# A change to a kernel

A Trainium2 kernel in raw Bass. Each change is traced through the code before it is run; then its result is given, and at the end why.

## The inputs

From the reference program:

~~~python
kernel_name = 'mk_flamingo_gated_d1_seqx_r4_bb9a1c'
~~~

The reference program's inputs, by name, type and shape:

~~~text
x: float32 [4, 1024, 256]
ctx_1024: float32 [4, 154, 256]
mask_BxS2_bk0: bool [4, 154]
g_xattn: float32 [1]
g_ffn: float32 [1]
L0_xattn_rms_scale: float32 [256]
L0_xattn_q_w: float32 [4, 256, 64]
L0_xattn_kv_w: float32 [2, 1, 256, 64]
L0_xattn_out_w: float32 [4, 64, 256]
L0_ffn_W1: float32 [1024, 256]
L0_ffn_b1: float32 [1024]
L0_ffn_W2: float32 [256, 1024]
L0_ffn_b2: float32 [256]
~~~

## The kernel

This version passes the check below. Parts that the changes do not touch are left out, as marked.

~~~python
from contextlib import ExitStack
import numpy as np
import concourse.bass as bass
from concourse import mybir
F32 = mybir.dt.float32
F32R = mybir.dt.float32r
U8 = mybir.dt.uint8
ALU = mybir.AluOpType
ACT = mybir.ActivationFunctionType
AX = mybir.AxisListType
P = 128
LN_EPS = 1e-5
# ... lines 13 to 15 left out
def flamingo_block(nc, x, ctx_main, ctx_tail, mask, gates, rms_scale, wq, wk, wv, wo, w1t, b1, w2t, b2,
                   rope_q_cos, rope_q_sin, rope_k_cos, rope_k_sin, ident, out):
    B, T, D = x.shape
    H = wo.shape[1]
    C = wo.shape[0]
    S = mask.shape[1]
    F = w1t.shape[1]
    KD = D // P
    NT = 4
    GT = NT * P
    NG = B * T // GT
    NF = F // P
    TAIL = S - P
    TP = 32
    HP = H // 2
    CT = B + 1
    assert H * TP == P and B * TP == P and 2 * C == P and NG == 2 * B and KD == 2
    x_g = x.rearrange("b (h t p) d -> (b h) p t d", h=2, t=NT)
    out_g = out.rearrange("b (h t p) d -> (b h) p t d", h=2, t=NT)
    with ExitStack() as ctx:
        def sb(name, shape, dt=F32):
            return ctx.enter_context(nc.sbuf_tensor(name, shape, dt))
        def sem(name):
            return ctx.enter_context(nc.semaphore(name))
        ident_sb = sb("ident_sb", [P, P])
# ... lines 41 to 43 left out
        gate = sb("gate", [P, 2])
# ... lines 45 to 48 left out
        scale_raw = sb("scale_raw", [P, KD])
        scale1 = sb("scale1", [P, KD])
        wq_hi = sb("wq_hi", [P, KD, H * C], F32R)
        wq_lo = sb("wq_lo", [P, KD, H * C], F32R)
        wkv_raw = sb("wkv_raw", [P, KD, 3, C])
        wkv_s = sb("wkv_s", [P, KD, 3, C])
        wo_raw = sb("wo_raw", [P, H, D])
        w_tern = [sb("w1_tern", [P, KD * F], F32R), sb("w2_tern", [P, NF * D], F32R)]
# ... lines 57 to 59 left out
        b1_sb = sb("b1_sb", [P, NF])
        b2_gated = sb("b2_gated", [P, D])
        mask_u8 = sb("mask_u8", [P, B, S], U8)
        mask_bias = sb("mask_bias", [P, B, S])
        mask_now = sb("mask_now", [P, S])
# ... lines 65 to 72 left out
        vw_hi = sb("vw_hi", [P, B, H + 1, D], F32R)
        vw_lo = sb("vw_lo", [P, B, H + 1, D], F32R)
        x_sb = [sb(f"x_sb{p}", [P, NT, D]) for p in range(2)]
        bn1 = sb("bn1", [P, NT, 6])
        mv1 = sb("mv1", [P, NT, 2])
        ve1 = sb("ve1", [P, NT])
        r1 = sb("r1", [P, NT])
        xn = sb("xn", [P, NT, D])
        xnT_hi = sb("xnT_hi", [P, KD, GT], F32R)
        xnT_lo = sb("xnT_lo", [P, KD, GT], F32R)
        q_cos = [sb(f"q_cos{j}", [P, D]) for j in range(2)]
        q_sin = [sb(f"q_sin{j}", [P, D]) for j in range(2)]
        qT_hi = [sb(f"qT_hi{j}", [P, HP, P], F32R) for j in range(2)]
        qT_lo = [sb(f"qT_lo{j}", [P, HP, P], F32R) for j in range(2)]
# ... lines 87 to 90 left out
        pT_hi = [sb(f"pT_hi{j}", [P, H + 1, P], F32R) for j in range(2)]
        pT_lo = [sb(f"pT_lo{j}", [P, H + 1, P], F32R) for j in range(2)]
# ... lines 93 to 96 left out
        x1nT_hi = sb("x1nT_hi", [P, KD, GT], F32R)
        x1nT_lo = sb("x1nT_lo", [P, KD, GT], F32R)
        prob = [sb(f"prob{t}", [P, H, S]) for t in range(NT)]
        prob_tail = sb("prob_tail", [P, NT, H, TP])
        x1_both = sb("x1_both", [P, 2 * NT * D])
        x1 = [x1_both[:, NT * D * p:NT * D * (p + 1)].rearrange("p (t d) -> p t d", t=NT) for p in range(2)]
        x1n = xn
        h_all = sb("h_all", [P, 4 * GT])
        h_act = [h_all[:, GT * j:GT * (j + 1)] for j in range(4)]
        hT_hi = sb("hT_hi", [P, NF, GT], F32R)
        hT_lo = sb("hT_lo", [P, NF, GT], F32R)
# ... lines 108 to 113 left out
        w2_raw = sb("w2_raw", [P, NF * D])
        of_x1, of_w2 = Borrow(x1_both), Borrow(w2_raw)
        of_hi = Borrow(hT_hi[:].rearrange("p c t -> p (c t)"))
        of_lo = Borrow(hT_lo[:].rearrange("p c t -> p (c t)"))
        ctx_flat = of_w2.take(CT * D)
        ctx_sb = ctx_flat.rearrange("p (t d) -> p t d", t=CT)
        ctx_nT = ctx_flat.rearrange("p (k s) -> p k s", k=KD)
        k_rot = of_w2.take(CT * P).rearrange("p (t j c) -> p t j c", t=CT, j=2)
        ctx_n = of_x1.take(CT * D).rearrange("p (t d) -> p t d", t=CT)
        b2_raw = of_x1.take(D)
        k_a, k_b = (s_neg[j][:].rearrange("p h s -> p (h s)")[:, 0:CT * C].rearrange("p (t j c) -> p t j c", t=CT, j=2)
                    for j in range(2))
        wq_s = prob[0][:].rearrange("p h s -> p (h s)")[:, 0:KD * H * C].rearrange("p (k n) -> p k n", k=KD)
        wq_raw = of_x1.take(KD * H * C).rearrange("p (k n) -> p k n", k=KD)
# ... lines 128 to 130 left out
        w_abs = of_lo.take(KD * F)
        wo_hi = of_lo.take(H * D).rearrange("p (h d) -> p h d", h=H)
        wo_lo = of_lo.take(H * D).rearrange("p (h d) -> p h d", h=H)
        w_raw = [h_all, w2_raw]
        w_low = x1_both[:, NT * D:]
        def psum(name):
            return [ctx.enter_context(nc.psum_tensor(f"{name}{j}", [P, 512], F32)) for j in range(2)]
        ps_t, ps_m, ps_s, ps_h = psum("ps_t"), psum("ps_m"), psum("ps_s"), psum("ps_h")
        ctx_in, tab_in, wkv_in, wq_in, wo_in, w_in, gate_in, mask_in, b2_in, ident_in, rope_in = (
            sem(n) for n in ("ctx_in", "tab_in", "wkv_in", "wq_in", "wo_in", "w_in", "gate_in", "mask_in",
                             "b2_in", "ident_in", "rope_in"))
        x_in = [sem("x_in0"), sem("x_in1")]
        out_done = [sem("out_done0"), sem("out_done1")]
        const_set, ctx_zeroed, zeros_set, gate_set = (
            sem(n) for n in ("const_set", "ctx_zeroed", "zeros_set", "gate_set"))
        ctx_bn_done, ctx_stats, ctx_ms_done, ctx_rstd, ctx_normed, ctxT_filled, ctxT_copied = (
            sem(n) for n in ("ctx_bn_done", "ctx_stats", "ctx_ms_done", "ctx_rstd", "ctx_normed",
                             "ctxT_filled", "ctxT_copied"))
        scale1_set, wkv_scaled, wq_scaled, wq_hi_set, wq_set, wo_hi_set, wo_set = (
            sem(n) for n in ("scale1_set", "wkv_scaled", "wq_scaled", "wq_hi_set", "wq_set", "wo_hi_set", "wo_set"))
        k_filled, k_products, k_rotated, kT_filled, kk_hi_set, kk_set = (
            sem(n) for n in ("k_filled", "k_products", "k_rotated", "kT_filled", "kk_hi_set", "kk_set"))
        v_filled, v_hi_set, v_set, v_tail_set, vw_filled, vw_hi_set, vw_set = (
            sem(n) for n in ("v_filled", "v_hi_set", "v_set", "v_tail_set", "vw_filled", "vw_hi_set", "vw_set"))
        w_summed, w_total, w_scaled, w_thr_set, w_low_set, w_set, b2_set, mask_f_set, mask_now_set = (
            sem(n) for n in ("w_summed", "w_total", "w_scaled", "w_thr_set", "w_low_set", "w_set", "b2_set",
                             "mask_f_set", "mask_now_set"))
# ... lines 158 to 191 stand in the diff
            step(1, 1, 0)
            with eng.Fori(1, B - 1, 1) as b:
                step(b * 2, 0, b)
                step(b * 2 + 1, 1, b)
            for i in range(NG - 2, NG + 2):
                step(i, i % 2, i // 2)
        VW = [(b, h) for b in range(B) for h in (0, 2, None)]
        vw_banks = [ps_h[0], ps_h[1], ps_s[0], ps_s[1]]
        def vw_slot(dst, b, h):
            if h is None:
                return dst[:, b, H, :], slice(0, D)
            return dst[:, b, h:h + 2, :].rearrange("p a d -> p (a d)"), slice(0, 2 * D)
        def kk_parts(dst, rows, col):
            main = ps_s[0][rows, :].rearrange("p (b s) -> p b s", b=B)
            tails = ps_s[1][rows, 0:P].rearrange("p (b s) -> p b s", b=B)[:, :, 0:TAIL]
            return [(dst[rows, :, col:col + P], main), (dst[rows, :, col + P:col + S], tails)]
        block = ctx.enter_context(nc.Block())
        @block.sync
        def _(sp):
            sp.dma_start(ctx_sb[:, 0:B, :], ctx_main.rearrange("b p d -> p b d")).then_inc(ctx_in, 16)
            sp.wait_ge(ctx_zeroed, 1)
            for b in range(B):
                sp.dma_start(ctx_sb[TP * b:TP * b + TAIL, B, :], ctx_tail[b]).then_inc(ctx_in, 16)
            sp.dma_start(x_sb[0][:], x_g[0]).then_inc(x_in[0], 16)
            sp.dma_start(rq_cos[:], rope_q_cos).then_inc(rope_in, 16)
            sp.dma_start(rq_sin[:], rope_q_sin).then_inc(rope_in, 16)
            sp.dma_start(x_sb[1][:], x_g[1]).then_inc(x_in[1], 16)
            sp.dma_start(b1_sb[:], b1).then_inc(w_in, 16)
            sp.dma_start(w_raw[0][:].rearrange("p (k f) -> p k f", k=KD),
                         w1t.rearrange("(k p) f -> p k f", p=P)).then_inc(w_in, 16)
            sp.wait_ge(v_filled, 2)
            sp.wait_ge(kT_filled, 2)
            sp.dma_start(w_raw[1][:].rearrange("p (k f) -> p k f", k=NF),
                         w2t.rearrange("(k p) d -> p k d", p=P)).then_inc(w_in, 16)
# ... lines 226 to 232 stand in the diff
                    sp.dma_start(x_sb[p][:], x_g[i + 2]).then_inc(x_in[p], 16)
            loop(sp, step, lambda: None)
            for p in range(2):
                sp.wait_ge(out_done[p], 16 * B)
        @block.gpsimd
        def _(pool):
# ... lines 239 to 253 left out
            def rstd(ve, r, var_sem, rstd_sem, i):
                pool.wait_ge(var_sem, i + 1)
                pool.tensor_tensor(r[:], ve[:], neghalf[:, 0:NT], ALU.pow).then_inc(rstd_sem, 1)
            rstd(ve1, r1, ln1_var, ln1_rstd, 0)
            pool.memset(prob_tail[:], 0.0).then_inc(zeros_set, 1)
# ... lines 259 to 268 left out
            def step(i, p, b):
                att, nxt, f1, _ = has(i)
                def add_b2():
                    if f1:
                        pool.wait_ge(x1n_done, i * NT)
                        if isinstance(i, int) and i == 1:
                            pool.wait_ge(b2_set, 1)
                        b2s = b2_gated[:].rearrange("p (a d) -> p a d", a=1).to_broadcast([P, NT, D])
                        pool.tensor_tensor(x1[1 - p], x1[1 - p], b2s, ALU.add).then_inc(y_base, 1)
                if not att:
# ... lines 279 to 285 stand in the diff
                    pool.wait_ge(inv_done, i * NT + (t + 1))
                    inv = p_inv[:, t, :].rearrange("p (h a) -> p h a", a=1)
                    main, tail = prob[t][:, :, 0:P], prob[t][:, :, P:S]
                    pool.tensor_tensor(main, main, inv.to_broadcast([P, H, P]), ALU.mult)
                    pool.tensor_tensor(prob_tail[:, t, :, 0:TAIL], tail, inv.to_broadcast([P, H, TAIL]),
# ... lines 291 to 305 stand in the diff
        def _(act):
            act.dma_start(ident_sb[:], ident).then_inc(ident_in, 16)
            act.dma_start(scale_raw[:], rms_scale).then_inc(wkv_in, 16)
            act.dma_start(wkv_raw[:, :, 0, :], wk.rearrange("(k p) c -> p k c", p=P)).then_inc(wkv_in, 16)
# ... lines 310 to 317 left out
            nc.scalar.activation(gate[:], gate_raw[:], ACT.Tanh).then_inc(gate_set, 1)
            act.wait_ge(wo_in, 32)
            nc.scalar.activation(wo_hi[:], wo_raw[:], ACT.Copy).then_inc(wo_hi_set, 1)
            for k in range(KD):
                act.wait_ge(ctxT_filled, k + 1)
                nc.scalar.activation(ctx_nT[:, k, 0:B * P], ps_s[k][:], ACT.Copy).then_inc(ctxT_copied, 1)
            act.wait_ge(ctxT_filled, 3)
            nc.scalar.activation(ctx_nT[:, :, B * P:], ps_h[0][:, 0:KD * P].rearrange("p (k s) -> p k s", k=KD),
                                 ACT.Copy).then_inc(ctxT_copied, 1)
            def hi_part(n, dst, src):
# ... lines 328 to 334 stand in the diff
                nc.scalar.activation(v_tmp[C:P, cols], ps[C:P], ACT.Copy).then_inc(v_hi_set, 1)
            act.wait_ge(kT_filled, 2)
            act.wait_ge(zeros_set, 3)
            for half in range(2):
                rows = slice(C * half, C * (half + 1))
                for dst, src in kk_parts(kk_hi, rows, S * half):
                    nc.scalar.activation(dst, src, ACT.Copy).then_inc(kk_hi_set, 1)
            for n, (b, h) in enumerate(VW):
                act.wait_ge(vw_filled, n + 1)
                dst, cols = vw_slot(vw_hi, b, h)
                nc.scalar.activation(dst, vw_banks[n % 4][:, cols], ACT.Copy, scale=gate[:, 0:1]).then_inc(vw_hi_set, 1)
            act.wait_ge(w_in, 16 * 3)
            for m in range(2):
                if m:
                    act.wait_ge(w_summed, m)
                nc.scalar.activation(w_abs[:], w_raw[m][:, :], ACT.Abs, accum_out=w_sums[:, m:m + 1]).then_inc(w_summed, 1)
# ... lines 351 to 357 stand in the diff
                        e = nc.scalar.activation(prob[t][:, h, :], s_neg[t % 2][:, h, :], ACT.Exp,
                                                 bias=s_min[t % 2][:, h:h + 1], scale=-1.0,
                                                 accum_out=p_sum[:, t, h:h + 1])
                    e.then_inc(exp_done, 1)
# ... lines 362 to 411 stand in the diff
            dve.wait_ge(ctx_in, 16 * (B + 1))
            for t in range(CT):
                dve.bn_stats(ctx_bn[:, t, :], ctx_sb[:, t, :]).then_inc(ctx_bn_done, 1)
# ... lines 415 to 418 left out
            def sums1(i, p, b):
                dve.wait_ge(x_in[p], b * 16 + 16)
                for t in range(NT):
                    dve.bn_stats(bn1[:, t, :], x_sb[p][:, t, :]).then_inc(bn1_done, 1)
# ... lines 423 to 428 left out
            def variances1(i):
                variances(i, bn1, mv1, ln1_stats, ve1, ln1_var, 1.0 + RMS_EPS, LN_EPS * RMS_EPS)
            def variances2(i):
                variances(i, bn2, mv2, ln2_stats, ve2, ln2_var, 1.0, LN_EPS)
            def norm1(i, p):
                dve.wait_ge(ln1_rstd, i + 1)
                for t in range(NT):
                    dve.tensor_scalar(xn[:, t, :], x_sb[p][:, t, :], mv1[:, t, 0:1], r1[:, t:t + 1],
                                      ALU.subtract, ALU.mult).then_inc(xn_done, 1)
            def lo_part(n, dst, src, hi):
                dve.wait_ge(t_hi, n + 1)
                dve.tensor_tensor(dst, src, hi, ALU.subtract).then_inc(t_lo, 1)
# ... lines 441 to 443 left out
            for k in range(KD):
# ... lines 445 to 449 left out
            sums1(0, 0, 0)
            dve.wait_ge(bn1_done, NT)
            variances1(0)
            dve.wait_ge(wq_in, 16)
            for k in range(KD):
                dve.tensor_scalar(wq_s[:, k], wq_raw[:, k], scale1[:, k:k + 1], None, ALU.mult).then_inc(wq_scaled, 1)
            dve.wait_ge(wq_scaled, KD)
# ... lines 457 to 459 left out
            norm1(0, 0)
            dve.wait_ge(k_filled, 1)
            dve.wait_ge(tab_in, 32)
            kps = ps_h[1][:, 0:CT * C].rearrange("p (t j c) -> p t j c", t=CT, j=2)
# ... lines 464 to 466 left out
                                  ALU.mult).then_inc(k_products, 1)
            dve.wait_ge(k_products, 4)
            for j in range(2):
# ... lines 470 to 476 stand in the diff
            dve.wait_ge(kk_hi_set, 4)
            for half in range(2):
                rows = slice(C * half, C * (half + 1))
                for (dst, src), (hi, _) in zip(kk_parts(kk_lo, rows, S * half), kk_parts(kk_hi, rows, S * half)):
                    dve.tensor_tensor(dst, src, hi, ALU.subtract).then_inc(kk_set, 1)
            dve.wait_ge(mask_in, 16)
            dve.tensor_scalar(mask_bias[:], mask_u8[:], MASK_FILL, -MASK_FILL, ALU.mult, ALU.add).then_inc(mask_f_set, 1)
            dve.wait_ge(gate_set, 1)
            dve.wait_ge(b2_in, 16)
            dve.tensor_scalar(b2_gated[:], b2_raw, gate[:, 1:2], None, ALU.mult).then_inc(b2_set, 1)
            for n, (b, h) in enumerate(VW):
                dve.wait_ge(vw_hi_set, n + 1)
                hi, cols = vw_slot(vw_hi, b, h)
                dve.scalar_tensor_tensor(vw_slot(vw_lo, b, h)[0], vw_banks[n % 4][:, cols], gate[:, 0:1], hi,
# ... lines 491 to 493 left out
            def ternary():
                dve.wait_ge(w_total, 1)
                dve.tensor_scalar(w_scale[:], ps_h[0][:, 0:2], 1.0 / (D * F), 1e-8, ALU.mult,
# ... lines 497 to 501 left out
                for n in range(4):
                    m, cols = n // 2, slice(n % 2 * NT * D, (n % 2 + 1) * NT * D)
# ... lines 504 to 508 left out
                    dve.scalar_tensor_tensor(w_tern[m][:, cols], w_raw[m][:, cols], w_thr[:, 0, m:m + 1], w_low,
                                             ALU.is_gt, ALU.subtract).then_inc(w_set, 1)
            def step(i, p, b):
# ... lines 512 to 520 stand in the diff
                                      q.rearrange("p (a c) -> p a c", a=2 * H), cos, ALU.mult)
                    sin = rq_sin[:, pos].rearrange("p (a j) c -> p a j c", a=1).to_broadcast([P, H, 2, C // 2])
                    dve.tensor_tensor(q_sin[t % 2][:].rearrange("p (h j c) -> p h j c", h=H, j=2)[:, :, ::-1, :],
# ... lines 524 to 531 stand in the diff
                    dve.tensor_tensor(s[:, 0, :], ps_s[0][:, 0:S], mask_now[:], ALU.add).then_inc(s_first, 1)
                    for h in range(1, H):
                        dve.tensor_tensor_reduce(
                            s[:, h, :], ps_s[h // 2][:, S * (h % 2):S * (h % 2 + 1)], mask_now[:],
                            1.0, 3.4e38, ALU.add, ALU.min, least[:, h:h + 1])
                    dve.wait_ge(s_first, i * NT + (t + 1))
                    dve.tensor_reduce(least[:, 0:1], s[:, 0, :], AX.X, ALU.min).then_inc(s_masked, 1)
                def inverse(t):
                    dve.wait_ge(exp_done, i * NT + (t + 1))
                    dve.reciprocal(p_inv[:, t, :], p_sum[:, t, :]).then_inc(inv_done, 1)
# ... lines 542 to 564 stand in the diff
                def split_h(c):
                    if not f1:
# ... lines 567 to 645 stand in the diff
        def _(pe):
            def products(dst, pairs):
                for n, (lhs, rhs) in enumerate(pairs):
                    m = pe.matmul(dst, lhs, rhs, start=(n == 0), stop=(n == len(pairs) - 1))
                return m
            def transposed_tiles(n, dst, src, k):
                if not (isinstance(n, int) and n < 2):
                    pe.wait_ge(t_lo, n - 1)
                for t in range(NT):
                    m = pe.transpose(dst[:, P * t:P * (t + 1)], src[:, t, P * k:P * (k + 1)], ident_sb[:])
                m.then_inc(t_filled, 1)
            pe.wait_ge(ident_in, 16)
            pe.wait_ge(ctx_normed, CT)
            for k in range(KD):
                for t in range(B):
                    m = pe.transpose(ps_s[k][:, P * t:P * (t + 1)], ctx_n[:, t, P * k:P * (k + 1)], ident_sb[:])
                m.then_inc(ctxT_filled, 1)
            for k in range(KD):
                m = pe.transpose(ps_h[0][:, P * k:P * (k + 1)], ctx_n[:, B, P * k:P * (k + 1)], ident_sb[:])
# ... lines 665 to 671 stand in the diff
                m = products(ps_h[1][:, C * t:C * (t + 1)],
                             [(ctx_nT[:, k, P * t:P * (t + 1)], wkv_s[:, k, 0, :]) for k in range(KD)])
            m.then_inc(k_filled, 1)
            for cols, dst in ((slice(0, B * P), ps_m[0][:]), (slice(B * P, CT * P), ps_m[1][:, 0:P])):
                products(dst, [(wkv_s[:, k, 1:3, :].rearrange("p a c -> p (a c)"), ctx_nT[:, k, cols])
                               for k in range(KD)]).then_inc(v_filled, 1)
            pe.wait_ge(k_rotated, 2)
            for t in range(CT):
                dst = ps_s[0][:, P * t:P * (t + 1)] if t < B else ps_s[1][:, 0:P]
                m = pe.transpose(dst, k_rot[:, t].rearrange("p j c -> p (j c)"), ident_sb[:])
# ... lines 682 to 699 left out
            def sum_weights():
                pe.wait_ge(w_summed, 2)
                pe.wait_ge(const_set, 2)
                pe.matmul(ps_h[0][:, 0:2], ones_sb[:], w_sums[:], start=True, stop=True).then_inc(w_total, 1)
# ... lines 704 to 718 stand in the diff
                                   for a, w in ((xnT_hi, wq_hi), (xnT_hi, wq_lo), (xnT_lo, wq_hi))]
                             ).then_inc(m_filled, 1)
# ... lines 721 to 737 stand in the diff
                        m = products(ps_s[a][:, 0:2 * S],
                                     [(qT_hi[t % 2][:, a, :], kk_hi[:, b, :]), (qT_hi[t % 2][:, a, :], kk_lo[:, b, :]),
                                      (qT_lo[t % 2][:, a, :], kk_hi[:, b, :])])
                    m.then_inc(s_filled, 1)
                def p_T(t):
# ... lines 743 to 759 stand in the diff
                                   for a, w in ((hi, vw_hi), (hi, vw_lo), (lo, vw_hi))]).then_inc(m_filled, 1)
                def x1_T():
# ... lines 762 to 773 stand in the diff
                        pe.wait_ge(h_gelu, i * NF + (c - 1 - NF))
                    w = w_tern[0][:].rearrange("p (k f) -> p k f", k=KD)
                    products(ps_h[c % 2][:], [(w[:, k, P * c:P * (c + 1)], a[:, k, :]) for k in range(KD)
                                              for a in (x1nT_hi, x1nT_lo)]).then_inc(h_filled, 1)
                def ffn_out(t):
                    if not y:
                        return
                    if t == 0:
                        pe.wait_ge(h_split, i * NF - NF)
                    w = w_tern[1][:].rearrange("p (c d) -> p c d", c=NF)
# ... lines 784 to 793 stand in the diff
                q_T(1)
                scores(0)
                q(2)
                ffn_out(2)
# ... lines 798 to 825 stand in the diff
def _rotation(positions, half):
    timescale = np.float32(MAX_WAVELENGTH) ** (np.float32(1.0 / half) * np.arange(half, dtype=np.float32))
    angle = positions.astype(np.float32)[..., None] / timescale.astype(np.float32)
    return np.cos(angle).astype(np.float32), np.sin(angle).astype(np.float32)
def kernel(x, ctx_1024, mask_BxS2_bk0, g_xattn, g_ffn, L0_xattn_rms_scale, L0_xattn_q_w, L0_xattn_kv_w,
# ... lines 831 to 835 left out
    B, T, D = x.shape
    S = memory.shape[1]
    H, _, C = q_w.shape
    p, half = np.arange(P), C // 2
    q_cos, q_sin = _rotation(S + p[:, None] + P * np.arange(T // P)[None, :], half)
# ... lines 841 to 843 left out
    tables = {
        "rope_q_cos": q_cos, "rope_q_sin": np.stack([q_sin, -q_sin], 2),
# ... lines 846 to 848 left out
    arrays = {
# ... lines 850 to 853 left out
        "rms_scale": np.asarray(L0_xattn_rms_scale).reshape(D // P, P).T,
        "wq": q_w.transpose(1, 0, 2).reshape(D, H * C),
# ... lines 856 to 863 left out
    args = {name: nc.dram_tensor(f"in_{name}", a.shape, mybir.dt.from_np(a.dtype), kind="ExternalInput").ap()
            for name, a in arrays.items()}
    out = nc.dram_tensor("out_x", x.shape, F32, kind="ExternalOutput").ap()
# ... lines 867 to 869 left out
~~~

## The check

Each version is built for the chip and then run in the instruction-level simulator with its race detector on. The run must end, and the outputs must be finite and agree with the reference within bounds. A version can fail by a data race, a semaphore race, a deadlock, NaN or inf, wrong values, a read of memory that it has not written, or a refusal by the build. The simulator fills memory that was never written with NaN and refuses most reads of bytes that still belong to an earlier tile.

## Change 1, to the kernel above

~~~diff
--- before.py
+++ after.py
@@ -158,34 +158,39 @@
         t_filled, t_hi, t_lo = sem("t_filled"), sem("t_hi"), sem("t_lo")
         m_filled, m_read = sem("m_filled"), sem("m_read")
         s_filled, s_first, s_masked = sem("s_filled"), sem("s_first"), sem("s_masked")
-        h_filled, h_gelu, h_hi, h_split = sem("h_filled"), sem("h_gelu"), sem("h_hi"), sem("h_split")
+        h_filled, h_gelu, h_split = sem("h_filled"), sem("h_gelu"), sem("h_split")
         bn1_done, ln1_stats, ln1_var, ln1_rstd, xn_done = (
             sem(n) for n in ("bn1_done", "ln1_stats", "ln1_var", "ln1_rstd", "xn_done"))
         bn2_done, ln2_stats, ln2_var, ln2_rstd, x1n_done = (
             sem(n) for n in ("bn2_done", "ln2_stats", "ln2_var", "ln2_rstd", "x1n_done"))
         q_roped, exp_done, inv_done, prob_done, y_base = (
             sem(n) for n in ("q_roped", "exp_done", "inv_done", "prob_done", "y_base"))
-        T_SLOT = {"x1n": 0, "q": 2, "p": 6, "xn": 14}
-        def t_use(i, kind, k=0):
-            if isinstance(i, int) and i == NG:
-                return 16 * i - 2 + k
-            return i * 16 + (T_SLOT[kind] + k)
-        def t_bank(kind, k=0):
-            return ps_t[(T_SLOT[kind] + k) % 2]
-        M_SLOT = {"q": (0, 1, 4, 6), "y": (2, 3, 5, 7), "att": (8, 9, 10, 11)}
-        def m_use(i, kind, t):
-            if isinstance(i, int) and i < 2:
-                return 8 * i + {"q": 0, "att": 4}[kind] + t
-            if isinstance(i, int) and i >= NG:
-                return 12 * NG - 8 + 4 * (i - NG) + t
-            return i * 12 + (M_SLOT[kind][t] - 8)
-        def m_bank(i, kind, t):
-            alone = isinstance(i, int) and (i < 2 or i >= NG)
-            return ps_m[(t if alone else M_SLOT[kind][t]) % 2]
         def has(i):
             if not isinstance(i, int):
                 return True, True, True, True
             return i < NG, i + 1 < NG, 1 <= i <= NG, i >= 2
+        T_ORDER = ("q0", "q1", "q2", "x1n0", "x1n1", "q3", "p0", "tail0", "p1", "tail1", "xn0", "xn1",
+                   "p2", "tail2", "p3", "tail3")
+        M_ORDER = ("q0", "q1", "y0", "y1", "q2", "y2", "q3", "y3", "att0", "att1", "att2", "att3")
+        def present(order, i):
+            att, nxt, f1, y = has(i)
+            stage = {"q": att, "p": att, "tail": att, "att": att, "xn": nxt, "x1n": f1, "y": y}
+            return [u for u in order if stage[u[:-1]]]
+        def use(order, first, i, what):
+            if isinstance(i, int):
+                return first + sum(len(present(order, j)) for j in range(i)) + present(order, i).index(what)
+            ahead = use(order, first, 2, what) - 2 * len(order)
+            return i * len(order) + ahead
+        def t_use(i, what):
+            return use(T_ORDER, KD, i, what)
+        def m_use(i, what):
+            return use(M_ORDER, 0, i, what)
+        def bank(banks, uses, i, what):
+            return banks[uses(i if isinstance(i, int) else 2, what) % 2]
+        def t_bank(i, what):
+            return bank(ps_t, t_use, i, what)
+        def m_bank(i, what):
+            return bank(ps_m, m_use, i, what)
         def loop(eng, step, between):
             step(0, 0, 0)
             between()
@@ -226,7 +231,7 @@
             def step(i, p, b):
                 att, _, _, y = has(i)
                 if y:
-                    sp.wait_ge(m_read, m_use(i, "y", NT - 1) + 1)
+                    sp.wait_ge(m_read, m_use(i, f"y{NT - 1}") + 1)
                     sp.dma_start(out_g[i - 2], x1[p][:]).then_inc(out_done[p], 16)
                 if att and not (isinstance(i, int) and i + 2 >= NG):
                     sp.wait_ge(bn2_done, i * NT + NT)
@@ -279,7 +284,7 @@
                     add_b2()
                     return
                 def rope_add(t):
-                    pool.wait_ge(m_read, m_use(i, "q", t) + 1)
+                    pool.wait_ge(m_read, m_use(i, f"q{t}") + 1)
                     q = q_cos[t % 2]
                     pool.tensor_tensor(q[:], q[:], q_sin[t % 2][:], ALU.add).then_inc(q_roped, 1)
                 def normalise(t):
@@ -291,15 +296,15 @@
                                        ALU.mult).then_inc(prob_done, 1)
                 rope_add(0)
                 rope_add(1)
+                if nxt:
+                    rstd(ve1, r1, ln1_var, ln1_rstd, i + 1)
                 rope_add(2)
                 normalise(0)
                 rope_add(3)
-                add_b2()
                 normalise(1)
                 normalise(2)
-                if nxt:
-                    rstd(ve1, r1, ln1_var, ln1_rstd, i + 1)
                 normalise(3)
+                add_b2()
                 rstd(ve2, r2, ln2_var, ln2_rstd, i)
             loop(pool, step, lambda: None)
         @block.scalar
@@ -328,7 +333,7 @@
                 act.wait_ge(t_filled, n + 1)
                 nc.scalar.activation(dst, src, ACT.Copy).then_inc(t_hi, 1)
             for k in range(KD):
-                hi_part(k, xnT_hi[:, k, :], t_bank("xn", k)[:])
+                hi_part(k, xnT_hi[:, k, :], ps_t[k][:])
             for n, (cols, ps) in enumerate(((slice(0, B * P), ps_m[0][:]), (slice(B * P, CT * P), ps_m[1][:, 0:P]))):
                 act.wait_ge(v_filled, n + 1)
                 nc.scalar.activation(v_T[0:C, cols], ps[0:C], ACT.Copy).then_inc(v_hi_set, 1)
@@ -351,7 +356,7 @@
             def step(i, p, b):
                 att, nxt, f1, _ = has(i)
                 def q_hi(t):
-                    hi_part(t_use(i, "q", t), qT_hi[t % 2][:].rearrange("p a b -> p (a b)"), t_bank("q", t)[:, 0:D])
+                    hi_part(t_use(i, f"q{t}"), qT_hi[t % 2][:].rearrange("p a b -> p (a b)"), t_bank(i, f"q{t}")[:, 0:D])
                 def exps(t):
                     act.wait_ge(s_masked, i * NT + (t + 1))
                     for h in range(H):
@@ -362,50 +367,55 @@
                 def p_hi(t):
                     if t < 2:
                         if not (isinstance(i, int) and i == 0):
-                            act.wait_ge(m_filled, m_use(i - 1, "att", t + 2) + 1)
+                            act.wait_ge(m_filled, m_use(i - 1, f"att{t + 2}") + 1)
                     else:
-                        act.wait_ge(m_filled, m_use(i, "att", t - 2) + 1)
-                    hi_part(t_use(i, "p", 2 * t), pT_hi[t % 2][:, 0:H, :].rearrange("p h s -> p (h s)"),
-                            t_bank("p", 2 * t)[:])
-                    hi_part(t_use(i, "p", 2 * t + 1), pT_hi[t % 2][:, H, :], t_bank("p", 2 * t + 1)[:, 0:P])
+                        act.wait_ge(m_filled, m_use(i, f"att{t - 2}") + 1)
+                    hi_part(t_use(i, f"p{t}"), pT_hi[t % 2][:, 0:H, :].rearrange("p h s -> p (h s)"),
+                            t_bank(i, f"p{t}")[:])
+                    hi_part(t_use(i, f"tail{t}"), pT_hi[t % 2][:, H, :], t_bank(i, f"tail{t}")[:, 0:P])
                 def gelu(c):
                     if not f1:
                         return
                     act.wait_ge(h_filled, i * NF + (c + 1 - NF))
                     if not (isinstance(i, int) and i == 1 and c < 4):
                         act.wait_ge(h_split, i * NF + (c - 3 - NF))
-                    nc.scalar.activation(h_act[c % 4][:], ps_h[c % 2][:], ACT.Gelu,
-                                         bias=b1_sb[:, c:c + 1]).then_inc(h_gelu, 1)
-                if f1:
-                    for k in range(KD):
-                        hi_part(t_use(i, "x1n", k), x1nT_hi[:, k, :], t_bank("x1n", k)[:])
+                    for dst in (h_act[c % 4][:], hT_hi[:, c, :]):
+                        g = nc.scalar.activation(dst, ps_h[c % 2][:], ACT.Gelu, bias=b1_sb[:, c:c + 1])
+                    g.then_inc(h_gelu, 1)
+                def x1n_hi():
+                    if f1:
+                        for k in range(KD):
+                            hi_part(t_use(i, f"x1n{k}"), x1nT_hi[:, k, :], t_bank(i, f"x1n{k}")[:])
+                def xn_hi():
+                    if nxt:
+                        for k in range(KD):
+                            hi_part(t_use(i, f"xn{k}"), xnT_hi[:, k, :], t_bank(i, f"xn{k}")[:])
                 if att:
                     q_hi(0)
                     q_hi(1)
                     exps(0)
                     q_hi(2)
                     exps(1)
+                x1n_hi()
+                if att:
+                    exps(2)
                     q_hi(3)
-                    exps(2)
                     p_hi(0)
-                    exps(3)
                 gelu(0)
                 if att:
+                    exps(3)
                     p_hi(1)
+                xn_hi()
                 gelu(1)
+                gelu(2)
                 if att:
                     p_hi(2)
-                gelu(2)
+                gelu(3)
+                gelu(4)
                 if att:
                     p_hi(3)
-                gelu(3)
-                gelu(4)
-                gelu(5)
-                if nxt:
-                    for k in range(KD):
-                        hi_part(t_use(i, "xn", k), xnT_hi[:, k, :], t_bank("xn", k)[:])
-                gelu(6)
-                gelu(7)
+                for c in range(5, NF):
+                    gelu(c)
             loop(act, step, lambda: None)
         @block.vector
         def _(dve):
@@ -470,7 +480,7 @@
                 dve.tensor_tensor(k_rot[:, :, j, :], k_a[:].rearrange("p t j c -> p t (j c)"),
                                   k_b[:].rearrange("p t j c -> p t (j c)"), ALU.add).then_inc(k_rotated, 1)
             for k in range(KD):
-                lo_part(k, xnT_lo[:, k, :], t_bank("xn", k)[:], xnT_hi[:, k, :])
+                lo_part(k, xnT_lo[:, k, :], ps_t[k][:], xnT_hi[:, k, :])
             for n, (cols, ps) in enumerate(((slice(0, B * P), ps_m[0][:]), (slice(B * P, CT * P), ps_m[1][:, 0:P]))):
                 dve.wait_ge(v_hi_set, 2 * n + 2)
                 dve.tensor_tensor(v_T[C:P, cols], ps[C:P], v_tmp[C:P, cols], ALU.subtract).then_inc(v_set, 1)
@@ -512,9 +522,9 @@
                 att, nxt, f1, y = has(i)
                 first = isinstance(i, int) and i == 0
                 def rope(t):
-                    n = m_use(i, "q", t)
+                    n = m_use(i, f"q{t}")
                     dve.wait_ge(m_filled, n + 1)
-                    q = m_bank(i, "q", t)[:, 0:D]
+                    q = m_bank(i, f"q{t}")[:, 0:D]
                     pos = NT * p + t
                     cos = rq_cos[:, pos, :].rearrange("p (a c) -> p a c", a=1).to_broadcast([P, 2 * H, C // 2])
                     dve.tensor_tensor(q_cos[t % 2][:].rearrange("p (a c) -> p a c", a=2 * H),
@@ -524,8 +534,8 @@
                                       q.rearrange("p (h j c) -> p h j c", h=H, j=2), sin,
                                       ALU.mult).then_inc(m_read, 1)
                 def q_lo(t):
-                    lo_part(t_use(i, "q", t), qT_lo[t % 2][:].rearrange("p a b -> p (a b)"),
-                            t_bank("q", t)[:, 0:D], qT_hi[t % 2][:].rearrange("p a b -> p (a b)"))
+                    lo_part(t_use(i, f"q{t}"), qT_lo[t % 2][:].rearrange("p a b -> p (a b)"),
+                            t_bank(i, f"q{t}")[:, 0:D], qT_hi[t % 2][:].rearrange("p a b -> p (a b)"))
                 def mask_and_min(t):
                     dve.wait_ge(s_filled, i * NT + (t + 1))
                     s, least = s_neg[t % 2], s_min[t % 2]
@@ -542,23 +552,23 @@
                 def ffn_out(t):
                     if not y:
                         return
-                    n = m_use(i, "y", t)
+                    n = m_use(i, f"y{t}")
                     dve.wait_ge(m_filled, n + 1)
                     dve.wait_ge(y_base, i - 1)
                     ys = x1[p][:, t, :]
-                    dve.scalar_tensor_tensor(ys, m_bank(i, "y", t)[:, 0:D], gate[:, 1:2], ys,
+                    dve.scalar_tensor_tensor(ys, m_bank(i, f"y{t}")[:, 0:D], gate[:, 1:2], ys,
                                              ALU.mult, ALU.add).then_inc(m_read, 1)
                 def p_lo(t):
-                    lo_part(t_use(i, "p", 2 * t), pT_lo[t % 2][:, 0:H, :].rearrange("p h s -> p (h s)"),
-                            t_bank("p", 2 * t)[:], pT_hi[t % 2][:, 0:H, :].rearrange("p h s -> p (h s)"))
-                    lo_part(t_use(i, "p", 2 * t + 1), pT_lo[t % 2][:, H, :], t_bank("p", 2 * t + 1)[:, 0:P],
+                    lo_part(t_use(i, f"p{t}"), pT_lo[t % 2][:, 0:H, :].rearrange("p h s -> p (h s)"),
+                            t_bank(i, f"p{t}")[:], pT_hi[t % 2][:, 0:H, :].rearrange("p h s -> p (h s)"))
+                    lo_part(t_use(i, f"tail{t}"), pT_lo[t % 2][:, H, :], t_bank(i, f"tail{t}")[:, 0:P],
                             pT_hi[t % 2][:, H, :])
                 def residual(t):
-                    n = m_use(i, "att", t)
+                    n = m_use(i, f"att{t}")
                     dve.wait_ge(m_filled, n + 1)
                     if t == 0 and not (isinstance(i, int) and i < 2):
                         dve.wait_ge(out_done[p], b * 16)
-                    dve.tensor_tensor(x1[p][:, t, :], m_bank(i, "att", t)[:, 0:D], x_sb[p][:, t, :],
+                    dve.tensor_tensor(x1[p][:, t, :], m_bank(i, f"att{t}")[:, 0:D], x_sb[p][:, t, :],
                                       ALU.add).then_inc(m_read, 1)
                     dve.wait_ge(m_read, n + 1)
                     dve.bn_stats(bn2[:, t, :], x1[p][:, t, :]).then_inc(bn2_done, 1)
@@ -567,79 +577,78 @@
                         return
                     g = i * NF + (c + 1 - NF)
                     dve.wait_ge(h_gelu, g)
-                    dve.tensor_copy(hT_hi[:, c, :], h_act[c % 4][:]).then_inc(h_hi, 1)
-                    dve.wait_ge(h_hi, g)
                     dve.tensor_tensor(hT_lo[:, c, :], h_act[c % 4][:], hT_hi[:, c, :], ALU.subtract).then_inc(h_split, 1)
-                if att:
-                    if p == 0:
-                        dve.tensor_copy(mask_now[:], mask_bias[:, b, :]).then_inc(mask_now_set, 1)
-                    rope(0)
-                    rope(1)
-                if f1:
-                    for k in range(KD):
-                        lo_part(t_use(i, "x1n", k), x1nT_lo[:, k, :], t_bank("x1n", k)[:], x1nT_hi[:, k, :])
-                ffn_out(0)
-                if att:
-                    q_lo(0)
-                    if p == 0:
-                        dve.wait_ge(mask_now_set, b + 1)
-                ffn_out(1)
-                if att:
-                    q_lo(1)
-                    mask_and_min(0)
-                    rope(2)
-                ffn_out(2)
-                if att:
-                    q_lo(2)
-                    mask_and_min(1)
-                    inverse(0)
-                    rope(3)
-                ffn_out(3)
-                if att:
-                    q_lo(3)
-                    mask_and_min(2)
-                    inverse(1)
-                    mask_and_min(3)
-                    inverse(2)
-                if nxt:
-                    sums1(i + 1, 1 - p, b if p == 0 else b + 1)
-                    dve.wait_ge(bn1_done, i * NT + 2 * NT)
-                if att:
-                    p_lo(0)
+                def x1n_lo():
+                    if f1:
+                        for k in range(KD):
+                            lo_part(t_use(i, f"x1n{k}"), x1nT_lo[:, k, :], t_bank(i, f"x1n{k}")[:], x1nT_hi[:, k, :])
+                def xn_lo():
                     if nxt:
-                        variances1(i + 1)
-                    inverse(3)
-                split_h(0)
-                if att:
-                    residual(0)
-                    p_lo(1)
-                if nxt:
-                    norm1(i + 1, 1 - p)
-                split_h(1)
-                if att:
-                    residual(1)
-                    p_lo(2)
-                split_h(2)
-                if att:
-                    residual(2)
-                    p_lo(3)
-                split_h(3)
-                split_h(4)
-                if att:
-                    residual(3)
-                    dve.wait_ge(bn2_done, i * NT + NT)
-                split_h(5)
-                if att:
-                    variances2(i)
-                if nxt:
-                    for k in range(KD):
-                        lo_part(t_use(i, "xn", k), xnT_lo[:, k, :], t_bank("xn", k)[:], xnT_hi[:, k, :])
-                split_h(6)
-                if att:
+                        for k in range(KD):
+                            lo_part(t_use(i, f"xn{k}"), xnT_lo[:, k, :], t_bank(i, f"xn{k}")[:], xnT_hi[:, k, :])
+                def norm2():
                     dve.wait_ge(ln2_rstd, i + 1)
                     for t in range(NT):
                         dve.tensor_scalar(x1n[:, t, :], x1[p][:, t, :], mv2[:, t, 0:1], r2[:, t:t + 1],
                                           ALU.subtract, ALU.mult).then_inc(x1n_done, 1)
+                if not att:
+                    x1n_lo()
+                    for t in range(NT):
+                        ffn_out(t)
+                    for c in range(NF):
+                        split_h(c)
+                    return
+                if p == 0:
+                    dve.tensor_copy(mask_now[:], mask_bias[:, b, :]).then_inc(mask_now_set, 1)
+                rope(0)
+                rope(1)
+                if nxt:
+                    sums1(i + 1, 1 - p, b if p == 0 else b + 1)
+                ffn_out(0)
+                q_lo(0)
+                if nxt:
+                    dve.wait_ge(bn1_done, i * NT + 2 * NT)
+                    variances1(i + 1)
+                ffn_out(1)
+                q_lo(1)
+                if p == 0:
+                    dve.wait_ge(mask_now_set, b + 1)
+                mask_and_min(0)
+                rope(2)
+                ffn_out(2)
+                q_lo(2)
+                mask_and_min(1)
+                inverse(0)
+                rope(3)
+                x1n_lo()
+                mask_and_min(2)
+                inverse(1)
+                ffn_out(3)
+                q_lo(3)
+                if nxt:
+                    norm1(i + 1, 1 - p)
+                p_lo(0)
+                mask_and_min(3)
+                inverse(2)
+                residual(0)
+                inverse(3)
+                p_lo(1)
+                xn_lo()
+                residual(1)
+                split_h(0)
+                split_h(1)
+                p_lo(2)
+                split_h(2)
+                residual(2)
+                split_h(3)
+                p_lo(3)
+                split_h(4)
+                split_h(5)
+                residual(3)
+                dve.wait_ge(bn2_done, i * NT + NT)
+                variances2(i)
+                split_h(6)
+                norm2()
                 split_h(7)
             loop(dve, step, ternary)
         @block.tensor
@@ -665,7 +674,7 @@
             m.then_inc(ctxT_filled, 1)
             pe.wait_ge(xn_done, NT)
             for k in range(KD):
-                transposed_tiles(k, t_bank("xn", k), xn, k)
+                transposed_tiles(k, ps_t[k], xn, k)
             pe.wait_ge(wkv_scaled, KD)
             pe.wait_ge(ctxT_copied, 3)
             for t in range(CT):
@@ -704,15 +713,16 @@
             def step(i, p, b):
                 att, nxt, f1, y = has(i)
                 def bank_m(kind, t):
-                    n = m_use(i, kind, t)
+                    n = m_use(i, f"{kind}{t}")
                     if not (isinstance(n, int) and n < 2):
                         pe.wait_ge(m_read, n - 1)
-                    return m_bank(i, kind, t)[:, 0:D]
+                    return m_bank(i, f"{kind}{t}")[:, 0:D]
                 def q(t):
                     if not att:
                         return
                     if t == 0:
-                        pe.wait_ge(t_lo, xn_ready)
+                        ready = KD if isinstance(i, int) and i == 0 else t_use(i - 1, "xn1") + 1
+                        pe.wait_ge(t_lo, ready)
                     tile = slice(P * t, P * (t + 1))
                     dst = bank_m("q", t)
                     products(dst, [(a[:, k, tile], w[:, k, :]) for k in range(KD)
@@ -721,17 +731,17 @@
                 def q_T(t):
                     if not att:
                         return
-                    n = t_use(i, "q", t)
+                    n = t_use(i, f"q{t}")
                     pe.wait_ge(t_lo, n - 1)
                     pe.wait_ge(q_roped, i * NT + (t + 1))
                     for a in range(HP):
-                        m = pe.transpose(t_bank("q", t)[:, P * a:P * (a + 1)], q_cos[t % 2][:, P * a:P * (a + 1)],
+                        m = pe.transpose(t_bank(i, f"q{t}")[:, P * a:P * (a + 1)], q_cos[t % 2][:, P * a:P * (a + 1)],
                                          ident_sb[:])
                     m.then_inc(t_filled, 1)
                 def scores(t):
                     if not att:
                         return
-                    pe.wait_ge(t_lo, t_use(i, "q", t) + 1)
+                    pe.wait_ge(t_lo, t_use(i, f"q{t}") + 1)
                     if not (isinstance(i, int) and i == 0 and t == 0):
                         pe.wait_ge(s_masked, i * NT + t)
                     for a in range(HP):
@@ -743,17 +753,17 @@
                     if not att:
                         return
                     pe.wait_ge(prob_done, i * NT + (t + 1))
-                    n = t_use(i, "p", 2 * t)
+                    n = t_use(i, f"p{t}")
                     pe.wait_ge(t_lo, n - 1)
                     for h in range(H):
-                        m = pe.transpose(t_bank("p", 2 * t)[:, P * h:P * (h + 1)], prob[t][:, h, 0:P], ident_sb[:])
+                        m = pe.transpose(t_bank(i, f"p{t}")[:, P * h:P * (h + 1)], prob[t][:, h, 0:P], ident_sb[:])
                     m.then_inc(t_filled, 1)
                     pe.wait_ge(t_lo, n)
-                    pe.transpose(t_bank("p", 2 * t + 1)[:, 0:P], prob_tail[:, t].rearrange("p h s -> p (h s)"), ident_sb[:]).then_inc(t_filled, 1)
+                    pe.transpose(t_bank(i, f"tail{t}")[:, 0:P], prob_tail[:, t].rearrange("p h s -> p (h s)"), ident_sb[:]).then_inc(t_filled, 1)
                 def attend(t):
                     if not att:
                         return
-                    pe.wait_ge(t_lo, t_use(i, "p", 2 * t + 1) + 1)
+                    pe.wait_ge(t_lo, t_use(i, f"tail{t}") + 1)
                     dst = bank_m("att", t)
                     hi, lo = pT_hi[t % 2], pT_lo[t % 2]
                     products(dst, [(a[:, c, :], w[:, b, c, :]) for c in range(H + 1)
@@ -762,12 +772,12 @@
                     if f1:
                         pe.wait_ge(x1n_done, i * NT)
                         for k in range(KD):
-                            transposed_tiles(t_use(i, "x1n", k), t_bank("x1n", k), x1n, k)
+                            transposed_tiles(t_use(i, f"x1n{k}"), t_bank(i, f"x1n{k}"), x1n, k)
                 def ffn_in(c):
                     if not f1:
                         return
                     if c == 0:
-                        pe.wait_ge(t_lo, t_use(i, "x1n", 1) + 1)
+                        pe.wait_ge(t_lo, t_use(i, "x1n1") + 1)
                         if isinstance(i, int) and i == 1:
                             pe.wait_ge(w_set, 4)
                     if not (isinstance(i, int) and i == 1 and c < 2):
@@ -784,10 +794,13 @@
                     dst = bank_m("y", t)
                     products(dst, [(a[:, c, P * t:P * (t + 1)], w[:, c, :]) for c in range(NF)
                                    for a in (hT_hi, hT_lo)]).then_inc(m_filled, 1)
-                xn_ready = 2 if isinstance(i, int) and i == 0 else i * 16
+                def xn_T():
+                    if nxt:
+                        pe.wait_ge(xn_done, i * NT + 2 * NT)
+                        for k in range(KD):
+                            transposed_tiles(t_use(i, f"xn{k}"), t_bank(i, f"xn{k}"), xn, k)
                 q(0)
                 q(1)
-                x1_T()
                 ffn_out(0)
                 q_T(0)
                 ffn_out(1)
@@ -798,28 +811,26 @@
                 q_T(2)
                 scores(1)
                 q(3)
+                x1_T()
+                scores(2)
                 ffn_out(3)
                 q_T(3)
-                scores(2)
-                scores(3)
                 p_T(0)
                 ffn_in(0)
+                scores(3)
+                ffn_in(1)
                 attend(0)
                 p_T(1)
-                ffn_in(1)
+                xn_T()
                 attend(1)
+                ffn_in(2)
                 p_T(2)
-                ffn_in(2)
+                ffn_in(3)
                 attend(2)
+                ffn_in(4)
                 p_T(3)
-                ffn_in(3)
-                ffn_in(4)
+                ffn_in(5)
                 attend(3)
-                ffn_in(5)
-                if nxt:
-                    pe.wait_ge(xn_done, i * NT + 2 * NT)
-                    for k in range(KD):
-                        transposed_tiles(t_use(i, "xn", k), t_bank("xn", k), xn, k)
                 ffn_in(6)
                 ffn_in(7)
             loop(pe, step, sum_weights)
~~~

### Trace

1. Hunks in order.
- Semaphores: `h_hi` is dropped. `T_SLOT`/`M_SLOT` give way to `T_ORDER`/`M_ORDER`, with use numbers counted per step by `present`, for banks `ps_t` and `ps_m`.
- sync: the output DMA waits on `m_use(i, "y3") + 1`.
- gpsimd: `rstd(ve1…)` moves ahead of `rope_add(2)`; `add_b2` moves behind `normalise(3)`.
- scalar: `gelu` writes both `h_act` and `hT_hi`; `x1n_hi`, `xn_hi` and `exps` are re-ordered.
- vector: `split_h` loses its copy and the `h_hi` wait; the step is re-ordered, with a separate `if not att:` branch.
- tensor: `xn_ready` becomes `ready`; `x1_T` moves behind `q(3)`; `xn_T` goes between `p_T(1)` and `attend(1)`.

2. Use numbers. B = 4, since `B * TP == P`, so NG = 8; NF = 8 fits the printed `gelu`/`split_h` 0 to 7.
- T uses start at KD = 2. Step 0 has 14 (no x1n), so step 1 starts at 16, step 2 at 32, each full step taking 16. Step 7 has no xn: 14 uses, 112 to 125. Step 8 has only x1n0 = 126 and x1n1 = 127.
- M uses: steps 0 and 1 have 8 each, steps 2 to 7 have 12 each, so step 8 starts at 16 + 72 = 88 with y0..y3 = 88..91. Step 9 has 92..95.
- Symbolic: `ahead` for T q0 is 32 - 32 = 0, for M q0 16 - 24 = -8. At i = 2 these give 32 and 16, which agrees. `m_use(i - 1, "att2")` at symbolic i = 2 gives 12 - 8 + 10 = 14; direct counting of step 1 gives 8 + 4 + 2 = 14. Per-step totals are even, so bank parity by `uses(2, …)` holds in the loop.

3. Do the queues use these orders in a full step?
- PE transposes: q0 q1 q2, x1n0 x1n1, q3, p0/tail0, p1/tail1, xn0 xn1, p2, p3. That is `T_ORDER`; scalar `hi_part` and vector `lo_part` calls follow the same sequence.
- PE into `ps_m`: q0 q1 y0 y1 q2 y2 q3 y3 att0..3; vector reads the same way. Counts and names agree.

4. Does the new scalar write to `hT_hi` overtake its readers?
- Readers are PE `ffn_out` (group i-2) and the last `split_h`. `gelu(c)` waits on `h_filled`, raised by `ffn_in(c)`, which PE issues after `ffn_out(3)`; the Trainium skill's TensorE page states that matmuls start and complete in program order.
- For c = 4, `act.wait_ge(h_split, i * NF + (c - 3 - NF))` covers every split of the step before. At i = 1 there is none before.
- `h_gelu` rises on the second activation, and scalar is strict FIFO, so `h_act` was written first. PE re-uses `ps_h[c % 2]` after `h_gelu` for c-2, hence after both reads. The setup borrower of `hT_hi` stands in left-out lines, but `ffn_in(0)` at i = 1 waits `w_set` 4, behind vector's setup work. The float32r destination is what `hi_part` already writes from scalar.

5. `x1n = xn` is one buffer. Can `norm1(i + 1)` overwrite x1n before `x1_T` reads it? Vector calls `x1n_lo()` first; it waits `t_hi`, behind `t_filled` of `x1_T`. `norm2` comes after `xn_lo`, behind `xn_T`. At step 7 `xn_lo` is empty, but x1n_lo is already past. Closed both ways.

6. Other re-used buffers.
- `mask_and_min(2)` needs `exps(0)` done: `inverse(0)` precedes it with its `exp_done` wait. `mask_and_min(3)` follows `inverse(1)`.
- `rope(2)` overwrites `q_cos[0]` after `q_lo(0)`; `rope(3)` comes after `q_lo(1)`.
- `xnT_hi/lo`: `xn_T` is issued after `q(3)`, and `t_filled` orders both writers.
- `q(0)` in step 1 waits for `t_use(0, "xn1") + 1` = 2 + 9 + 1 = 12, the xn1 split in step 0.
- `add_b2` still waits `x1n_done`; the next step's `ffn_out` waits `y_base` ≥ i - 1.

7. Does a full step (say i = 3) end? Gpsimd's early `rstd` waits for `variances1`, which comes before `rope(2)` on vector and needs only `ffn_out(0)` and `q_lo(0)`. PE `x1_T` needs q2's split, which vector does before `x1n_lo`. `ffn_out(2)` on PE needs y1 read: vector reads y1 before its `x1n_lo`. `exps(3)` behind `gelu(0)` needs `ffn_in(0)`, issued ahead of `scores(3)`. `attend(3)` behind `ffn_in(5)` needs `gelu(3)`, and that needs only the step before's splits. Everything advances. Steps 0, 1 and 7 drop stages without inverting that order.

8. Step 8: att false, nxt false, f1 true, y true. What remains on each queue?
- PE: `ffn_out(0)`, `ffn_out(1)`, `ffn_out(2)`, then `x1_T()`, `ffn_out(3)`, `ffn_in(0..7)`. The unchanged lines between the hunks read `q_T(1)`, `scores(0)`, `q(2)`, `ffn_out(2)`, so `ffn_out(2)` does precede `x1_T`.
- vector: the new branch, `x1n_lo()` first, then `for t in range(NT): ffn_out(t)`, then the splits.
- scalar: `x1n_hi()`, then the gelus.

9. Run with numbers. Entering step 8, `m_read` can reach 88 and `t_filled`/`t_hi`/`t_lo` 126.
- PE y0: n = 88, `pe.wait_ge(m_read, n - 1)` wants 87, passes. y1: wants 88, passes. y2: n = 90, wants 89. The 89th increment is vector's read of y0 in step 8.
- Vector stands in `x1n_lo`: `dve.wait_ge(t_hi, n + 1)` with n = 126 wants 127.
- Scalar stands in `hi_part`: `act.wait_ge(t_filled, 127)`.
- The 127th `t_filled` comes from `x1_T`, on PE behind the blocked `ffn_out(2)`.

So PE waits for vector, vector for scalar, scalar for PE. Can any other engine raise these? `m_read` is raised only by vector's rope, `ffn_out` and `residual`; `t_filled` only by PE. In the old code PE issued `x1_T()` before `ffn_out(0)`, which matched vector's x1n-first order; the tail branch kept that order while PE moved.

10. Step 9 has only y and would be fine, but is never reached. No race or unwritten read was found in steps 0 to 7. The cycle in step 8 does not depend on timing: two `ps_m` banks cannot hold y2 before y0 is read. The forecast is a hang in the second-last step.

Verdict before the run: it deadlocks (chance of passing: 3 in 100).

### Result

The version deadlocked.

~~~text
DeadlockException: Deadlock detected!
simulate(): machine quiescent with 41 timeline(s) still parked — deadlock:
  core 0 I-1097: parked on SemWait { wait: SyncWait { sync_type: semaphore, id: 155, ant_name: Some("t_filled"), wait_mode: sem_ge_imm, wait_value: Some(127), wait_reg: None }, receive_overhead_ns: 8 }
  core 0 I-131: parked on SemWait { wait: SyncWait { sync_type: semaphore, id: 159, ant_name: Some("m_read"), wait_mode: sem_ge_imm, wait_value: Some(92), wait_reg: None }, receive_overhead_ns: 0 }
  core 0 I-2324: parked on SemWait { wait: SyncWait { sync_type: semaphore, id: 156, ant_name: Some("t_hi"), wait_mode: sem_ge_imm, wait_value: Some(127), wait_reg: None }, receive_overhead_ns: 7 }
  core 0 I-4403: parked on SemWait { wait: SyncWait { sync_type: semaphore, id: 159, ant_name: Some("m_read"), wait_mode: sem_ge_imm, wait_value: Some(89), wait_reg: None }, receive_overhead_ns: 29 }
[cut]
~~~

## Trying a fix

Step 9 found this cycle. The printed waits fit: `m_read` 89 is PE's y2, `t_hi` 127 is vector's `x1n_lo`, `t_filled` 127 is scalar's `x1n_hi`, and `m_read` 92 is sync's y3 output wait. The list is cut. Vector must read y0 before waiting for x1n.

~~~diff
--- before.py
+++ after.py
@@ -593,7 +593,7 @@
                                           ALU.subtract, ALU.mult).then_inc(x1n_done, 1)
                 if not att:
-                    x1n_lo()
                     for t in range(NT):
                         ffn_out(t)
+                    x1n_lo()
                     for c in range(NF):
                         split_h(c)
~~~

Vector's reads of y0 and y1 raise `m_read` to 90, enough for y2 and y3. `x1_T` needs `t_lo` 125 and 126, both reached in step 7, so `ffn_out(3)` on PE never waits for `x1n_lo`. Counts and banks stay the same, and step 9 calls no x1n work. The remaining risk is a race or wrong value in the new `hT_hi` write or the reordered steps that the hang hid; the traced orders show none. Chance of passing: 91 in 100.

The patched version passed the check.

The run confirms that the patch cures the fault: the check, steps 8 and 9 included, ends without a race and with values within bounds. It was not run on a chip.

In the tail the patch asks for slightly more order than needed: `x1n_lo()` now also stands behind vector's `ffn_out(3)`. It could stand after `ffn_out(0)` or any later one. The change's reordering of the full steps stays.

## Why change 1 failed

Where each queue runs in order, the queue orders and the waits between them must together form no cycle; the orders need not be the same on every queue. With two `ps_m` banks, the third product of a tail step needs the first one read, so vector may not put a wait for a stage that PE issues after the third product in front of that read. This comes from the code.

Before change 1, PE issued `x1_T()` ahead of `ffn_out(0)`, and vector's `lo_part` calls for x1n also came before its `ffn_out(0)`. With `x1_T()` in front of the y products on PE, vector's wait for x1n needed no read of a y product, and this protected the tail.

A chip would hang too (not run), because no timing can raise these counts.

The trace in hindsight. The forecast of the hang was right. Step 9 decided it, with step 8 supplying the queue orders.

Step 7 is false in two details. `variances1` "needs only `ffn_out(0)` and `q_lo(0)`": `sums1` and a `bn1_done` wait precede it as well. `gelu(3)` "needs only the step before's splits": it also waits for `h_filled` and stands behind `p_hi(2)`. The conclusion that full steps advance stands, and the pass of the patched version bears it out.

Step 4 left the setup borrowers of `hT_hi` to omitted lines. The deadlock alone did not settle step 10's claim of no race; the patched version, which leaves steps 0 to 7 as they were, ran to the end with the race detector on and reported none.

To carry over. When a change moves a stage on one queue, trace each step that drops stages, at the head and in the tail, with its stage flags set. Follow every queue's order there together with its waits, with the two-bank wait values filled in, and look for a cycle.
